# A change to a kernel

A Trainium2 kernel in raw Bass. Each change is traced through the code before it is run; then its result is given, and at the end why.

## The inputs

From the reference program:

~~~python
kernel_name = 'mk_cond_seq_d1_seqx_r4_61c717'
~~~

The reference program's inputs, by name, type and shape:

~~~text
x: float32 [128, 64, 256]
cond_2048: float32 [128, 512]
mask_BxSx1_fk1: float32 [128, 64, 1]
L0_cond_ln_w: float32 [256]
L0_cond_ln_b: float32 [256]
L0_cond_Wq: float32 [256, 256]
L0_cond_bq: float32 [256]
L0_cond_Wk: float32 [256, 256]
L0_cond_bk: float32 [256]
L0_cond_Wv: float32 [256, 256]
L0_cond_bv: float32 [256]
L0_cond_W_emb: float32 [512, 512]
L0_cond_b_emb: float32 [512]
L0_cond_ln2_w: float32 [256]
L0_cond_ln2_b: float32 [256]
L0_cond_W_out: float32 [256, 256]
L0_cond_b_out: float32 [256]
~~~

## The kernel

This version passes the check below. Parts that the changes do not touch are left out, as marked.

~~~python
import numpy as np
import concourse.bass as bass
from concourse import mybir
from contextlib import ExitStack
def build_layer(nc, x, cond_t, columns_in, b_qvk, mask_rows, wq, wk, wv, w_emb, w_out, b_out, out):
    fp32 = mybir.dt.float32
    f32r = mybir.dt.float32r
    ALU = mybir.AluOpType
    ACT = mybir.ActivationFunctionType
    AX = mybir.AxisListType
    P = 128
    ROWS, D = x.shape
    BATCH, SEQ = mask_rows.shape
    HEADS = 8
    DH = D // HEADS
    C = D // P
    HC = HEADS // C
    GT = 512
    G = ROWS // GT
    T = GT // P
    GB = GT // SEQ
    E = cond_t.shape[0]
    EC = E // P
    AW = DH + 1
    EPS = 1e-5
    ctx = ExitStack()
    with ctx:
        def sb(name, shape, dt=fp32):
            return ctx.enter_context(nc.sbuf_tensor(name, shape, dt))
        def sem(name):
            return ctx.enter_context(nc.semaphore(name))
        x_all = sb("x_all", [P, G, T * D])
# ... lines 33 to 36 left out
        w_o_hi = sb("w_o_hi", [P, C, D], f32r)
        w_o_lo = sb("w_o_lo", [P, C, D], f32r)
        bo_all = sb("bo_all", [P, D])
        ident = sb("ident", [P, P])
        mod_scale = sb("mod_scale", [P, C, BATCH])
        mod_shift = sb("mod_shift", [P, C, BATCH])
# ... lines 43 to 45 left out
        neg_half = sb("neg_half", [P, T])
# ... lines 47 to 66 left out
        q_s = sb("q_s", [P, 2, T, D])
        v_s = sb("v_s", [P, 2, T, HEADS, AW])
        e_k = sb("e_k", [P, T, D])
        kv = sb("kv", [P, GB, C, AW])
        rk = sb("rk", [P, 2, GB // 2, C])
        q_t = sb("q_t", [P, C, GT])
        rq = sb("rq", [P, T * C, HC])
        y_s = sb("y_s", [P, T, D])
        ystat = sb("ystat", [P, T, 6])
        ymv = sb("ymv", [P, T, 2])
        yr = sb("yr", [P, 4, T])
        z_s = sb("z_s", [P, C, GT])
        th = sb("th", [P, C, GT])
        h_s = sb("h_s", [P, C, GT])
        h_hi = sb("h_hi", [P, C, GT], f32r)
        h_lo = sb("h_lo", [P, C, GT], f32r)
# ... lines 83 to 88 left out
        def bank(name):
            return ctx.enter_context(nc.psum_tensor(name, [P, 512], fp32))
        by = ctx.enter_context(nc.psum_tensor("by", [P, HC, 512], fp32))
        be = [by[:, 0, :], by[:, 1, :]]
        bt = [by[:, 2, :], by[:, 3, :]]
        bk_ = [bank("bk0"), bank("bk1")]
        bv_ = [bank("bv0"), bank("bv1")]
# ... lines 96 to 128 left out
        lo_d = sem("lo_d")
# ... lines 130 to 134 left out
        v_d = sem("v_d")
        qmax_d = sem("qmax_d")
        qsub_d = sem("qsub_d")
        qexp_d = sem("qexp_d")
        ekt_d = sem("ekt_d")
        ek_d = sem("ek_d")
        att_d = sem("att_d")
        rk_d = sem("rk_d")
        kv_d = sem("kv_d")
        eqt_d = sem("eqt_d")
        qt_d = sem("qt_d")
        y_d = sem("y_d")
        rq_d = sem("rq_d")
        ys_d = sem("ys_d")
        ystat_d = sem("ystat_d")
        ymv_d = sem("ymv_d")
        yve_d = sem("yve_d")
        yr_d = sem("yr_d")
        yhat_d = sem("yhat_d")
        yt_d = sem("yt_d")
        zs_d = sem("zs_d")
        z_d = sem("z_d")
        th_d = sem("th_d")
        h_d = sem("h_d")
        hhi_d = sem("hhi_d")
        hlo_d = sem("hlo_d")
        xb_d = sem("xb_d")
        o_d = sem("o_d")
        res_d = sem("res_d")
        block = ctx.enter_context(nc.Block())
        def wait(eng, s, n):
            if isinstance(n, int) and n <= 0:
                return
            eng.wait_ge(s, n)
        def wait_apart(eng, s, n):
            wait(eng, s, n)
            if not isinstance(n, int):
                eng.nop(nofuse=True)
        def steps(eng, body, after_first=None):
            def at(i):
                body(i, i % 2, i + 1 < G, 0 <= i < G, 0 <= i - 1 < G, 0 <= i - 2 < G)
            at(-1)
            if after_first:
                after_first()
            for i in (0, 1, 2):
                at(i)
            with eng.Fori(1, G // 2 - 1) as turn:
                body(2 * turn + 1, 1, True, True, True, True)
                body(2 * turn + 2, 0, True, True, True, True)
            for i in range(G - 1, G + 2):
                at(i)
        def last_step(i):
            return isinstance(i, int) and i == G + 1
        def last_y(i):
            return isinstance(i, int) and i == G
        def shift(eng, g, c):
            z = z_s[:, c, :].rearrange("p (b s) -> p b s", s=SEQ)
            return eng.tensor_tensor(z, z, mod_shift[:, c, span(g, GB)].unsqueeze(2).broadcast_to([P, GB, SEQ]),
                                     ALU.add)
        def h_low(eng, c):
            return eng.tensor_tensor(h_lo[:, c, :], h_s[:, c, :], h_hi[:, c, :].bitcast(fp32), ALU.subtract)
        x_h = x.rearrange("(g t p) d -> g p t d", t=T, p=P)
        o_h = out.rearrange("(g t p) d -> g p t d", t=T, p=P)
        def group_of(tensor, g):
            return tensor[:, g:g + 1, :] if isinstance(g, int) else tensor[:, bass.ds(g, 1), :]
        def span(g, n):
            return slice(g * n, g * n + n) if isinstance(g, int) else bass.ds(g * n, n)
        @block.sync
        def _(sp):
# ... lines 204 to 213 left out
            def store(g):
                wait(sp, res_d, 2 * g + 2)
                sp.dma_start(o_h[span(g, 1)].rearrange("g p t d -> p (g t) d"),
                             group_of(x_all, g).rearrange("p g (t d) -> p (g t) d", t=T)).then_inc(stored, 16)
            def body(i, par, N, F, B, O):
                if N and not (isinstance(i, int) and i < 1):
                    wait(sp, xstat_d, 4 * i)
                    load_x(i + 1, 1 - par)
                if O and not (isinstance(i, int) and i < 3):
                    store(i - 3)
            steps(sp, body)
# ... lines 225 to 231 left out
        def _(pool):
# ... lines 233 to 243 left out
            def select(g, parity):
                wait(pool, k_d, 2 * g - 2)
                nc.gpsimd.tensor_copy(sel[:, parity, :],
                                      pick[:, span(g, 1)].broadcast_to([P, P])).then_inc(sel_d, 1)
            def body(i, par, N, F, B, O):
                if O and not last_step(i):
                    g = i - 2
                    if isinstance(g, int) and g == 0:
                        pool.wait_ge(mod_ready, C)
                    for c in range(C):
                        wait(pool, zs_d, 2 * g + c + 1)
                        shift(nc.gpsimd, g, c).then_inc(z_d, 1)
# ... lines 256 to 269 left out
                if O and not last_step(i):
                    g = i - 2
                    for c in range(C):
                        wait(pool, hhi_d, 2 * g + c + 1)
                        wait(pool, o_d, 2 * g)
                        h_low(nc.gpsimd, c).then_inc(hlo_d, 1)
                if B:
                    g = i - 1
                    wait(pool, yhat_d, 4 * g)
                    wait(pool, yve_d, 2 * g + 2)
                    nc.gpsimd.tensor_tensor(yr[:, 1, :], yr[:, 0, :], neg_half[:, :], ALU.pow).then_inc(yr_d, 1)
                    wait(pool, yr_d, 2 * g + 1)
                    nc.gpsimd.tensor_tensor(yr[:, 3, :], yr[:, 2, :], yr[:, 1, :], ALU.mult).then_inc(yr_d, 1)
                    wait_apart(pool, yr_d, 2 * g + 2)
                    for t in range(T) if not last_y(i) else (0, 1):
                        nc.gpsimd.tensor_scalar(y_s[:, t, :], y_s[:, t, :], yr[:, 1, t:t + 1], yr[:, 3, t:t + 1],
                                                ALU.mult, ALU.add).then_inc(yhat_d, 1)
# ... lines 287 to 294 left out
            steps(pool, body)
        @block.scalar
        def _(act):
# ... lines 298 to 314 left out
            def body(i, par, N, F, B, O):
# ... lines 316 to 320 left out
                if B:
                    g = i - 1
                    for e in range(2):
                        wait(act, ekt_d, 2 * g + e + 1)
                        wait(act, att_d, g)
                        nc.scalar.activation(e_k[:, 2 * e:2 * e + 2, :].rearrange("p t d -> p (t d)"), be[e][:, :],
                                             ACT.Copy).then_inc(ek_d, 1)
                if B:
                    g = i - 1
                    for e in range(2):
                        wait(act, qsub_d, 4 * g + 2 * e + 2)
                        q2 = q_s[:, 1 - par, 2 * e:2 * e + 2, :].rearrange("p t d -> p (t d)")
                        nc.scalar.activation(q2, q2, ACT.Exp).then_inc(qexp_d, 1)
# ... lines 334 to 337 left out
                if B:
                    g = i - 1
                    wait(act, y_d, g)
                    for c in range(C):
                        wait(act, eqt_d, 2 * g + c + 1)
                        nc.scalar.activation(q_t[:, c, :], bt[c][:, :], ACT.Copy).then_inc(qt_d, 1)
                if O:
                    g = i - 2
                    for c in range(C):
                        wait(act, z_d, 2 * g + c + 1)
                        wait(act, h_d, 2 * g)
                        nc.scalar.activation(th[:, c, :], z_s[:, c, :], ACT.Tanh, scale=0.5).then_inc(th_d, 1)
# ... lines 350 to 357 left out
                if O:
                    g = i - 2
                    for c in range(C):
                        wait(act, h_d, 2 * g + c + 1)
                        wait(act, o_d, 2 * g)
                        nc.scalar.activation(h_hi[:, c, :], h_s[:, c, :], ACT.Copy).then_inc(hhi_d, 1)
# ... lines 364 to 375 left out
                if B and last_y(i):
                    g = i - 1
                    wait(act, yr_d, 2 * g + 2)
                    for t in (2, 3):
                        nc.scalar.activation(y_s[:, t, :], y_s[:, t, :], ACT.Identity, scale=yr[:, 1, t:t + 1],
                                             bias=yr[:, 3, t:t + 1]).then_inc(yhat_d, 1)
            act.wait_ge(small_in, 16)
            steps(act, body)
        @block.vector
        def _(dve):
# ... lines 386 to 466 left out
            def z_scaled(g):
                for c in range(C):
                    wait(dve, yt_d, 2 * g + c + 1)
                    wait(dve, h_d, 2 * g)
                    nc.vector.tensor_tensor(
                        z_s[:, c, :].rearrange("p (b s) -> p b s", s=SEQ),
                        be[c][:, :].rearrange("p (b s) -> p b s", s=SEQ),
                        mod_scale[:, c, span(g, GB)].unsqueeze(2).broadcast_to([P, GB, SEQ]),
                        ALU.mult).then_inc(zs_d, 1)
                    if isinstance(g, int) and last_step(g + 2):
                        wait(dve, zs_d, 2 * g + c + 1)
                        shift(nc.vector, g, c).then_inc(z_d, 1)
            def body(i, par, N, F, B, O):
# ... lines 480 to 502 left out
                if B:
                    g = i - 1
                    wait(dve, att_d, g + 1)
                    wait(dve, kv_d, 2 * g)
                    sums = [be[e][:, 0:GB // 2 * C * AW].rearrange("p (b c n) -> p b c n", c=C, n=AW)
                            for e in range(2)]
                    for e in range(2):
                        nc.vector.reciprocal(rk[:, e, :, :], sums[e][:, :, :, DH]).then_inc(rk_d, 1)
                    wait(dve, y_d, g)
                    for e in range(2):
                        wait(dve, rk_d, 2 * g + e + 1)
                        nc.vector.tensor_tensor(
                            kv[:, e:GB:2, :, :], sums[e],
                            rk[:, e, :, :].unsqueeze(3).broadcast_to([P, GB // 2, C, AW]),
                            ALU.mult).then_inc(kv_d, 1)
                if O:
                    g = i - 2
                    for c in range(C):
                        wait(dve, th_d, 2 * g + c + 1)
                        wait(dve, hlo_d, 2 * g)
                        nc.vector.scalar_tensor_tensor(h_s[:, c, :], th[:, c, :], 1.0, z_s[:, c, :],
                                                       ALU.add, ALU.mult).then_inc(h_d, 1)
                    if last_step(i):
                        for c in range(C):
                            wait(dve, hhi_d, 2 * g + c + 1)
                            wait(dve, o_d, 2 * g)
                            h_low(nc.vector, c).then_inc(hlo_d, 1)
                if F:
                    q_tiles(i, par, (0, 1))
                if B:
                    g = i - 1
                    y_of = by[:, :, 0:T * C * AW].rearrange("p h (j n) -> p j h n", n=AW)
                    TC = T * C // 2
                    wait(dve, yt_d, 2 * g)
                    wait(dve, ys_d, 2 * g)
                    wait(dve, yr_d, 2 * g)
                    wait(dve, y_d, g + 1)
                    nc.vector.reciprocal(rq[:, :, :], y_of[:, :, :, DH]).then_inc(rq_d, 1)
                    wait(dve, rq_d, g + 1)
                    for n in range(2):
                        half = slice(n * TC, n * TC + TC)
                        nc.vector.tensor_tensor(
                            y_s[:, 2 * n:2 * n + 2, :].rearrange("p t (c h d) -> p (t c) h d", c=C, h=HC),
                            y_of[:, half, :, 0:DH],
                            rq[:, half, :].unsqueeze(3).broadcast_to([P, TC, HC, DH]),
                            ALU.mult).then_inc(ys_d, 1)
                    for t in range(T):
                        wait(dve, ys_d, 2 * g + t // 2 + 1)
                        nc.vector.bn_stats(ystat[:, t, :], y_s[:, t, :]).then_inc(ystat_d, 1)
                    for t in range(T):
                        wait_apart(dve, ystat_d, 4 * g + t + 1)
                        nc.vector.bn_aggr(ymv[:, t, :], ystat[:, t, :]).then_inc(ymv_d, 1)
                    wait(dve, yhat_d, 4 * g)
                    wait_apart(dve, ymv_d, 4 * g + 4)
                    nc.vector.tensor_scalar(yr[:, 0, :], ymv[:, :, 1], 1.0, EPS, ALU.mult, ALU.add).then_inc(yve_d, 1)
                    nc.vector.tensor_scalar(yr[:, 2, :], ymv[:, :, 0], -1.0, None, ALU.mult).then_inc(yve_d, 1)
# ... lines 559 to 562 left out
                if O:
                    g = i - 2
                    wait(dve, xb_d, g + 1)
                    for e in range(2):
                        wait(dve, o_d, 2 * g + e + 1)
                        xg = group_of(x_all, g)[:, :, 2 * e * D:2 * e * D + 2 * D].rearrange("p g n -> p (g n)")
                        nc.vector.tensor_tensor(xg, bv_[e][:, :], xg, ALU.add).then_inc(res_d, 1)
            fold_and_mask()
            steps(dve, body, weights_k_o)
        @block.tensor
        def _(pe):
            def mm(dst, lhsT, rhs, start, stop):
                return nc.tensor.matmul(dst, lhsT, rhs, start=start, stop=stop)
# ... lines 576 to 619 left out
            def y_transposed(g, B):
                wait(pe, yhat_d, 4 * g + 4)
                for c in range(C):
                    if B:
                        wait(pe, ek_d, 2 * g + c + 3)
                    for t in range(T):
                        last = nc.tensor.transpose(be[c][:, t * P:t * P + P], y_s[:, t, c * P:c * P + P],
                                                   ident[:, :])
                    last.then_inc(yt_d, 1)
            def body(i, par, N, F, B, O):
# ... lines 630 to 660 left out
                if B:
                    g = i - 1
                    wait(pe, qexp_d, 2 * g + 2)
                    for c in range(C):
                        wait(pe, lo_d, 2 * (g + 1) + c + 1 if F else 2 * G)
                        for t in range(T):
                            last = nc.tensor.transpose(bt[c][:, t * P:t * P + P], q_s[:, 1 - par, t, c * P:c * P + P],
                                                       ident[:, :])
                        last.then_inc(eqt_d, 1)
                if B:
                    g = i - 1
                    wait(pe, ek_d, 2 * g + 2)
                    wait(pe, zs_d, 2 * g)
                    wait_apart(pe, v_d, 4 * g + 4)
                    for b in range(GB):
                        t, e = b // 2, b % 2
                        rows = slice(e * SEQ, e * SEQ + SEQ)
                        for c in range(C):
                            col = (t * C + c) * AW
                            for h in range(HC):
                                ch = c * P + h * DH
                                last = mm(be[e][h * DH:h * DH + DH, col:col + AW], e_k[rows, t, ch:ch + DH],
                                          v_s[rows, 1 - par, t, c * HC + h, :], True, True)
                    last.then_inc(att_d, 1)
# ... lines 685 to 690 left out
                if B:
                    g = i - 1
                    wait(pe, kv_d, 2 * g + 2)
                    wait(pe, qt_d, 2 * g + 2)
                    for b in range(GB):
                        t, e = b // 2, b % 2
                        for c in range(C):
                            col = (t * C + c) * AW
                            for h in range(HC):
                                rows = slice(h * DH, h * DH + DH)
                                last = mm(by[e * SEQ:e * SEQ + SEQ, h, col:col + AW],
                                          q_t[rows, c, b * SEQ:b * SEQ + SEQ], kv[rows, b, c, :], True, True)
                    last.then_inc(y_d, 1)
# ... lines 704 to 706 left out
                if O:
                    g = i - 2
                    wait(pe, hhi_d, 2 * g + 2)
                    for e in range(2):
                        wait(pe, qsub_d, 4 * i + e + 1 if F else 4 * G)
                        if not F:
                            wait(pe, res_d, 2 * g + e - 1)
                        for t in (2 * e, 2 * e + 1):
                            tok = slice(t * P, t * P + P)
                            dst = bv_[e][:, (t % 2) * D:(t % 2) * D + D]
                            for c in range(C):
                                mm(dst, h_hi[:, c, tok], w_o_hi[:, c, :], c == 0, False)
                                mm(dst, h_hi[:, c, tok], w_o_lo[:, c, :], False, False)
                            if t == 0:
                                wait(pe, hlo_d, 2 * g + 2)
                            for c in range(C):
                                last = mm(dst, h_lo[:, c, tok], w_o_hi[:, c, :], False, c == C - 1)
                        last.then_inc(o_d, 1)
            steps(pe, body)
_ARGS = ["x", "cond_t", "columns_in", "b_qvk", "mask_rows", "wq", "wk", "wv", "w_emb", "w_out", "b_out"]
def kernel(x, cond_2048, mask_BxSx1_fk1, L0_cond_ln_w, L0_cond_ln_b, L0_cond_Wq, L0_cond_bq, L0_cond_Wk, L0_cond_bk,
# ... lines 728 to 732 left out
    P = 128
# ... lines 734 to 743 left out
    for name, a in zip(_ARGS, arrays):
        a = np.ascontiguousarray(a)
        feed[f"in_{name}"] = a
        args.append(nc.dram_tensor(f"in_{name}", a.shape, mybir.dt.from_np(a.dtype), kind="ExternalInput").ap())
    out = nc.dram_tensor("out_0", (b * s, d), mybir.dt.float32, kind="ExternalOutput").ap()
# ... lines 749 to 752 left out
~~~

## The check

Each version is built for the chip and then run in the instruction-level simulator with its race detector on. The run must end, and the outputs must be finite and agree with the reference within bounds. A version can fail by a data race, a semaphore race, a deadlock, NaN or inf, wrong values, a read of memory that it has not written, or a refusal by the build. The simulator fills memory that was never written with NaN and refuses most reads of bytes that still belong to an earlier tile.

## Change 1, to the kernel above

~~~diff
--- before.py
+++ after.py
@@ -170,7 +170,7 @@
             wait(eng, s, n)
             if not isinstance(n, int):
                 eng.nop(nofuse=True)
-        def steps(eng, body, after_first=None):
+        def steps(eng, body, tail, after_first=None):
             def at(i):
                 body(i, i % 2, i + 1 < G, 0 <= i < G, 0 <= i - 1 < G, 0 <= i - 2 < G)
             at(-1)
@@ -181,18 +181,36 @@
             with eng.Fori(1, G // 2 - 1) as turn:
                 body(2 * turn + 1, 1, True, True, True, True)
                 body(2 * turn + 2, 0, True, True, True, True)
-            for i in range(G - 1, G + 2):
-                at(i)
-        def last_step(i):
-            return isinstance(i, int) and i == G + 1
-        def last_y(i):
-            return isinstance(i, int) and i == G
-        def shift(eng, g, c):
-            z = z_s[:, c, :].rearrange("p (b s) -> p b s", s=SEQ)
-            return eng.tensor_tensor(z, z, mod_shift[:, c, span(g, GB)].unsqueeze(2).broadcast_to([P, GB, SEQ]),
-                                     ALU.add)
-        def h_low(eng, c):
-            return eng.tensor_tensor(h_lo[:, c, :], h_s[:, c, :], h_hi[:, c, :].bitcast(fp32), ALU.subtract)
+            at(G - 1)
+            tail()
+        LA, LB = G - 1, G
+        def half(s):
+            return isinstance(s, int) and s >= LA
+        def size(s):
+            return T // 2 if half(s) else T
+        def tile0(s):
+            return T * LA + T // 2 * (s - LA) if half(s) else T * s
+        def part(s):
+            return T // 2 if half(s) and s == LB else 0
+        def free(s):
+            return min(s, LA) if half(s) else s
+        def toks(s):
+            return slice(part(s) * P, (part(s) + size(s)) * P)
+        def of_batches(mod, s, c):
+            n = 2 * size(s)
+            first = 2 * tile0(s)
+            b = slice(first, first + n) if isinstance(s, int) else bass.ds(first, n)
+            return mod[:, c, b].unsqueeze(2).broadcast_to([P, n, SEQ])
+        def shift(eng, s, c):
+            z = z_s[:, c, toks(s)].rearrange("p (b s) -> p b s", s=SEQ)
+            return eng.tensor_tensor(z, z, of_batches(mod_shift, s, c), ALU.add)
+        def h_low(eng, s, c):
+            n = toks(s)
+            return eng.tensor_tensor(h_lo[:, c, n], h_s[:, c, n], h_hi[:, c, n].bitcast(fp32), ALU.subtract)
+        def yt_bank(s, c):
+            if half(s):
+                return (be if s == LA else bt)[c]
+            return bk_[c] if isinstance(s, int) and s == LA - 1 else be[c]
         x_h = x.rearrange("(g t p) d -> g p t d", t=T, p=P)
         o_h = out.rearrange("(g t p) d -> g p t d", t=T, p=P)
         def group_of(tensor, g):
@@ -221,7 +239,10 @@
                     load_x(i + 1, 1 - par)
                 if O and not (isinstance(i, int) and i < 3):
                     store(i - 3)
-            steps(sp, body)
+            def tail():
+                store(G - 3)
+                store(G - 2)
+            steps(sp, body, tail)
             for e in range(2):
                 sp.wait_ge(res_d, 2 * (G - 1) + e + 1)
                 sp.dma_start(o_h[G - 1][:, 2 * e:2 * e + 2, :],
@@ -241,18 +262,35 @@
             nc.gpsimd.tensor_tensor(pick[:, :], ident[:, 0:G], ident[:, 32:32 + G], ALU.add).then_inc(pick_d, 1)
             pool.wait_ge(pick_d, 1)
             pool.memset(v_s[:, :, :, :, DH:AW], 1.0).then_inc(pool_init, 1)
+            def shifts(s):
+                for c in range(C):
+                    wait(pool, zs_d, 2 * s + c + 1)
+                    shift(nc.gpsimd, s, c).then_inc(z_d, 1)
+            def h_lows(s):
+                for c in range(C):
+                    wait(pool, hhi_d, 2 * s + c + 1)
+                    wait(pool, o_d, 2 * free(s))
+                    h_low(nc.gpsimd, s, c).then_inc(hlo_d, 1)
+            def normalise(s, own):
+                n = slice(part(s), part(s) + size(s))
+                wait(pool, yhat_d, 4 * free(s))
+                wait(pool, yve_d, 2 * s + 2)
+                nc.gpsimd.tensor_tensor(yr[:, 1, n], yr[:, 0, n], neg_half[:, n], ALU.pow).then_inc(yr_d, 1)
+                wait(pool, yr_d, 2 * s + 1)
+                nc.gpsimd.tensor_tensor(yr[:, 3, n], yr[:, 2, n], yr[:, 1, n], ALU.mult).then_inc(yr_d, 1)
+                wait_apart(pool, yr_d, 2 * s + 2)
+                for t in own:
+                    nc.gpsimd.tensor_scalar(y_s[:, t, :], y_s[:, t, :], yr[:, 1, t:t + 1], yr[:, 3, t:t + 1],
+                                            ALU.mult, ALU.add).then_inc(yhat_d, 1)
             def select(g, parity):
                 wait(pool, k_d, 2 * g - 2)
                 nc.gpsimd.tensor_copy(sel[:, parity, :],
                                       pick[:, span(g, 1)].broadcast_to([P, P])).then_inc(sel_d, 1)
             def body(i, par, N, F, B, O):
-                if O and not last_step(i):
-                    g = i - 2
-                    if isinstance(g, int) and g == 0:
+                if O:
+                    if isinstance(i, int) and i == 2:
                         pool.wait_ge(mod_ready, C)
-                    for c in range(C):
-                        wait(pool, zs_d, 2 * g + c + 1)
-                        shift(nc.gpsimd, g, c).then_inc(z_d, 1)
+                    shifts(i - 2)
                 if N:
                     g = i + 1
                     if isinstance(g, int) and g == 0:
@@ -267,23 +305,10 @@
                     wait_apart(pool, xr_d, 4 * g + 3)
                     nc.gpsimd.tensor_scalar(xr[:, 3, :], xr[:, 2, :], -1.0, 1.0, ALU.mult, ALU.add).then_inc(xr_d, 1)
                     select(g, 1 - par)
-                if O and not last_step(i):
-                    g = i - 2
-                    for c in range(C):
-                        wait(pool, hhi_d, 2 * g + c + 1)
-                        wait(pool, o_d, 2 * g)
-                        h_low(nc.gpsimd, c).then_inc(hlo_d, 1)
+                if O:
+                    h_lows(i - 2)
                 if B:
-                    g = i - 1
-                    wait(pool, yhat_d, 4 * g)
-                    wait(pool, yve_d, 2 * g + 2)
-                    nc.gpsimd.tensor_tensor(yr[:, 1, :], yr[:, 0, :], neg_half[:, :], ALU.pow).then_inc(yr_d, 1)
-                    wait(pool, yr_d, 2 * g + 1)
-                    nc.gpsimd.tensor_tensor(yr[:, 3, :], yr[:, 2, :], yr[:, 1, :], ALU.mult).then_inc(yr_d, 1)
-                    wait_apart(pool, yr_d, 2 * g + 2)
-                    for t in range(T) if not last_y(i) else (0, 1):
-                        nc.gpsimd.tensor_scalar(y_s[:, t, :], y_s[:, t, :], yr[:, 1, t:t + 1], yr[:, 3, t:t + 1],
-                                                ALU.mult, ALU.add).then_inc(yhat_d, 1)
+                    normalise(i - 1, range(T))
                 if F:
                     g = i
                     if isinstance(g, int) and g == 0:
@@ -292,7 +317,13 @@
                     xg = group_of(x_all, g).rearrange("p g (t d) -> p (g t) d", t=T)
                     nc.gpsimd.tensor_tensor(xg, xg, bo_all[:, :].unsqueeze(1).broadcast_to([P, T, D]),
                                             ALU.add).then_inc(xb_d, 1)
-            steps(pool, body)
+            def tail():
+                shifts(LA - 1)
+                normalise(LA, (0,))
+                h_lows(LA - 1)
+                normalise(LB, (2,))
+                h_lows(LA)
+            steps(pool, body, tail)
         @block.scalar
         def _(act):
             act.dma_start(small[:, :], columns_in).then_inc(small_in, 16)
@@ -312,6 +343,46 @@
                                      bqv[t][:, D:2 * D].rearrange("p (h d) -> p h d", d=DH), ACT.Copy,
                                      scale=mask_c[:, i * T + t:i * T + t + 1] if isinstance(i, int)
                                      else mask_c[:, bass.ds(i * T + t, 1)]).then_inc(v_d, 1)
+            def exp_k_copied(g):
+                for e in range(2):
+                    wait(act, ekt_d, 2 * g + e + 1)
+                    wait(act, att_d, g)
+                    nc.scalar.activation(e_k[:, 2 * e:2 * e + 2, :].rearrange("p t d -> p (t d)"), be[e][:, :],
+                                         ACT.Copy).then_inc(ek_d, 1)
+            def exp_q(g, parity):
+                for e in range(2):
+                    wait(act, qsub_d, 4 * g + 2 * e + 2)
+                    q2 = q_s[:, parity, 2 * e:2 * e + 2, :].rearrange("p t d -> p (t d)")
+                    nc.scalar.activation(q2, q2, ACT.Exp).then_inc(qexp_d, 1)
+            def q_copied(g):
+                wait(act, y_d, g)
+                for c in range(C):
+                    wait(act, eqt_d, 2 * g + c + 1)
+                    nc.scalar.activation(q_t[:, c, :], bt[c][:, :], ACT.Copy).then_inc(qt_d, 1)
+            def normalise(s, own):
+                wait(act, yr_d, 2 * s + 2)
+                for t in own:
+                    nc.scalar.activation(y_s[:, t, :], y_s[:, t, :], ACT.Identity, scale=yr[:, 1, t:t + 1],
+                                         bias=yr[:, 3, t:t + 1]).then_inc(yhat_d, 1)
+            def z_channels(s):
+                for c in range(C):
+                    wait(act, yt_d, 2 * s + c + 1)
+                    for b in range(2 * size(s)):
+                        to = slice(part(s) * P + b * SEQ, part(s) * P + b * SEQ + SEQ)
+                        n = 2 * tile0(s) + b
+                        z = nc.scalar.activation(z_s[:, c, to], yt_bank(s, c)[:, b * SEQ:b * SEQ + SEQ], ACT.Identity,
+                                                 scale=mod_scale[:, c, n:n + 1], bias=mod_shift[:, c, n:n + 1])
+                    z.then_inc(z_d, 1)
+            def tanh_z(s):
+                for c in range(C):
+                    wait(act, z_d, 2 * s + c + 1)
+                    wait(act, h_d, 2 * free(s))
+                    nc.scalar.activation(th[:, c, toks(s)], z_s[:, c, toks(s)], ACT.Tanh, scale=0.5).then_inc(th_d, 1)
+            def h_high(s):
+                for c in range(C):
+                    wait(act, h_d, 2 * s + c + 1)
+                    wait(act, o_d, 2 * free(s))
+                    nc.scalar.activation(h_hi[:, c, toks(s)], h_s[:, c, toks(s)], ACT.Copy).then_inc(hhi_d, 1)
             def body(i, par, N, F, B, O):
                 if F:
                     for c in range(C):
@@ -319,34 +390,16 @@
                         wait(act, qv_d, 4 * i)
                         nc.scalar.activation(xt_hi[:, c, :], bt[c][:, :], ACT.Copy).then_inc(hi_d, 1)
                 if B:
-                    g = i - 1
-                    for e in range(2):
-                        wait(act, ekt_d, 2 * g + e + 1)
-                        wait(act, att_d, g)
-                        nc.scalar.activation(e_k[:, 2 * e:2 * e + 2, :].rearrange("p t d -> p (t d)"), be[e][:, :],
-                                             ACT.Copy).then_inc(ek_d, 1)
-                if B:
-                    g = i - 1
-                    for e in range(2):
-                        wait(act, qsub_d, 4 * g + 2 * e + 2)
-                        q2 = q_s[:, 1 - par, 2 * e:2 * e + 2, :].rearrange("p t d -> p (t d)")
-                        nc.scalar.activation(q2, q2, ACT.Exp).then_inc(qexp_d, 1)
+                    exp_k_copied(i - 1)
+                    exp_q(i - 1, 1 - par)
                 if F:
                     for c in range(C):
                         wait(act, ksub_d, 2 * i + c + 1)
                         nc.scalar.activation(k_t[:, par, c, :], k_t[:, par, c, :], ACT.Exp).then_inc(kexp_d, 1)
                 if B:
-                    g = i - 1
-                    wait(act, y_d, g)
-                    for c in range(C):
-                        wait(act, eqt_d, 2 * g + c + 1)
-                        nc.scalar.activation(q_t[:, c, :], bt[c][:, :], ACT.Copy).then_inc(qt_d, 1)
+                    q_copied(i - 1)
                 if O:
-                    g = i - 2
-                    for c in range(C):
-                        wait(act, z_d, 2 * g + c + 1)
-                        wait(act, h_d, 2 * g)
-                        nc.scalar.activation(th[:, c, :], z_s[:, c, :], ACT.Tanh, scale=0.5).then_inc(th_d, 1)
+                    tanh_z(i - 2)
                 if F:
                     if isinstance(i, int) and i == 0:
                         act.wait_ge(emb_done, 1)
@@ -356,11 +409,7 @@
                     v_tile(i, par, 0)
                     v_tile(i, par, 1)
                 if O:
-                    g = i - 2
-                    for c in range(C):
-                        wait(act, h_d, 2 * g + c + 1)
-                        wait(act, o_d, 2 * g)
-                        nc.scalar.activation(h_hi[:, c, :], h_s[:, c, :], ACT.Copy).then_inc(hhi_d, 1)
+                    h_high(i - 2)
                 if N:
                     g = i + 1
                     wait(act, xr_d, 4 * g + 4)
@@ -373,14 +422,21 @@
                 if F:
                     v_tile(i, par, 2)
                     v_tile(i, par, 3)
-                if B and last_y(i):
-                    g = i - 1
-                    wait(act, yr_d, 2 * g + 2)
-                    for t in (2, 3):
-                        nc.scalar.activation(y_s[:, t, :], y_s[:, t, :], ACT.Identity, scale=yr[:, 1, t:t + 1],
-                                             bias=yr[:, 3, t:t + 1]).then_inc(yhat_d, 1)
+            def tail():
+                exp_k_copied(G - 1)
+                exp_q(G - 1, 1)
+                q_copied(G - 1)
+                tanh_z(LA - 1)
+                normalise(LA, (1,))
+                h_high(LA - 1)
+                tanh_z(LA)
+                normalise(LB, (3,))
+                h_high(LA)
+                z_channels(LB)
+                tanh_z(LB)
+                h_high(LB)
             act.wait_ge(small_in, 16)
-            steps(act, body)
+            steps(act, body, tail)
         @block.vector
         def _(dve):
             done = [0]
@@ -464,18 +520,78 @@
                     nc.vector.tensor_tensor(q_s[:, par, t, :].rearrange("p (h d) -> p h d", d=DH), q[t],
                                             qmax[:, t, :].unsqueeze(2).broadcast_to([P, HEADS, DH]),
                                             ALU.subtract).then_inc(qsub_d, 1)
-            def z_scaled(g):
-                for c in range(C):
-                    wait(dve, yt_d, 2 * g + c + 1)
-                    wait(dve, h_d, 2 * g)
+            y_of = by[:, :, 0:T * C * AW].rearrange("p h (j n) -> p j h n", n=AW)
+            TC = T * C // 2
+            def z_scaled(s):
+                n = 2 * size(s)
+                for c in range(C):
+                    wait(dve, yt_d, 2 * s + c + 1)
+                    wait(dve, h_d, 2 * free(s))
                     nc.vector.tensor_tensor(
-                        z_s[:, c, :].rearrange("p (b s) -> p b s", s=SEQ),
-                        be[c][:, :].rearrange("p (b s) -> p b s", s=SEQ),
-                        mod_scale[:, c, span(g, GB)].unsqueeze(2).broadcast_to([P, GB, SEQ]),
-                        ALU.mult).then_inc(zs_d, 1)
-                    if isinstance(g, int) and last_step(g + 2):
-                        wait(dve, zs_d, 2 * g + c + 1)
-                        shift(nc.vector, g, c).then_inc(z_d, 1)
+                        z_s[:, c, toks(s)].rearrange("p (b s) -> p b s", s=SEQ),
+                        yt_bank(s, c)[:, 0:n * SEQ].rearrange("p (b s) -> p b s", s=SEQ),
+                        of_batches(mod_scale, s, c), ALU.mult).then_inc(zs_d, 1)
+                    if half(s):
+                        wait(dve, zs_d, 2 * s + c + 1)
+                        shift(nc.vector, s, c).then_inc(z_d, 1)
+            def kv_scaled(g):
+                wait(dve, att_d, g + 1)
+                wait(dve, kv_d, 2 * g)
+                sums = [be[e][:, 0:GB // 2 * C * AW].rearrange("p (b c n) -> p b c n", c=C, n=AW)
+                        for e in range(2)]
+                for e in range(2):
+                    nc.vector.reciprocal(rk[:, e, :, :], sums[e][:, :, :, DH]).then_inc(rk_d, 1)
+                wait(dve, y_d, g)
+                for e in range(2):
+                    wait(dve, rk_d, 2 * g + e + 1)
+                    nc.vector.tensor_tensor(
+                        kv[:, e:GB:2, :, :], sums[e],
+                        rk[:, e, :, :].unsqueeze(3).broadcast_to([P, GB // 2, C, AW]),
+                        ALU.mult).then_inc(kv_d, 1)
+            def h_product(s):
+                for c in range(C):
+                    wait(dve, th_d, 2 * s + c + 1)
+                    wait(dve, hlo_d, 2 * free(s))
+                    nc.vector.scalar_tensor_tensor(h_s[:, c, toks(s)], th[:, c, toks(s)], 1.0, z_s[:, c, toks(s)],
+                                                   ALU.add, ALU.mult).then_inc(h_d, 1)
+            def h_lows(s):
+                for c in range(C):
+                    wait(dve, hhi_d, 2 * s + c + 1)
+                    wait(dve, o_d, 2 * free(s))
+                    h_low(nc.vector, s, c).then_inc(hlo_d, 1)
+            def y_sums(g):
+                wait(dve, yt_d, 2 * g)
+                wait(dve, ys_d, 2 * g)
+                wait(dve, yr_d, 2 * g)
+                wait(dve, y_d, g + 1)
+                nc.vector.reciprocal(rq[:, :, :], y_of[:, :, :, DH]).then_inc(rq_d, 1)
+                wait(dve, rq_d, g + 1)
+            def y_scaled(n):
+                part_of = slice(n * TC, n * TC + TC)
+                nc.vector.tensor_tensor(
+                    y_s[:, 2 * n:2 * n + 2, :].rearrange("p t (c h d) -> p (t c) h d", c=C, h=HC),
+                    y_of[:, part_of, :, 0:DH],
+                    rq[:, part_of, :].unsqueeze(3).broadcast_to([P, TC, HC, DH]),
+                    ALU.mult).then_inc(ys_d, 1)
+            def y_stats(s):
+                for t in range(size(s)):
+                    wait(dve, ys_d, (tile0(s) + t) // 2 + 1 if isinstance(s, int) else 2 * s + t // 2 + 1)
+                    nc.vector.bn_stats(ystat[:, part(s) + t, :], y_s[:, part(s) + t, :]).then_inc(ystat_d, 1)
+                for t in range(size(s)):
+                    wait_apart(dve, ystat_d, tile0(s) + t + 1)
+                    nc.vector.bn_aggr(ymv[:, part(s) + t, :], ystat[:, part(s) + t, :]).then_inc(ymv_d, 1)
+                n = slice(part(s), part(s) + size(s))
+                wait(dve, yhat_d, 4 * free(s))
+                wait_apart(dve, ymv_d, tile0(s) + size(s))
+                nc.vector.tensor_scalar(yr[:, 0, n], ymv[:, n, 1], 1.0, EPS, ALU.mult, ALU.add).then_inc(yve_d, 1)
+                nc.vector.tensor_scalar(yr[:, 2, n], ymv[:, n, 0], -1.0, None, ALU.mult).then_inc(yve_d, 1)
+            def residual(s):
+                wait(dve, xb_d, free(s) + 1)
+                for e in range(size(s) // 2):
+                    e = e + part(s) // 2
+                    wait(dve, o_d, 2 * free(s) + e + 1)
+                    xg = group_of(x_all, free(s))[:, :, 2 * e * D:2 * e * D + 2 * D].rearrange("p g n -> p (g n)")
+                    nc.vector.tensor_tensor(xg, bv_[e][:, :], xg, ALU.add).then_inc(res_d, 1)
             def body(i, par, N, F, B, O):
                 if F:
                     for c in range(C):
@@ -501,74 +617,40 @@
                 if N:
                     x_stats(i + 1, 1 - par)
                 if B:
-                    g = i - 1
-                    wait(dve, att_d, g + 1)
-                    wait(dve, kv_d, 2 * g)
-                    sums = [be[e][:, 0:GB // 2 * C * AW].rearrange("p (b c n) -> p b c n", c=C, n=AW)
-                            for e in range(2)]
-                    for e in range(2):
-                        nc.vector.reciprocal(rk[:, e, :, :], sums[e][:, :, :, DH]).then_inc(rk_d, 1)
-                    wait(dve, y_d, g)
-                    for e in range(2):
-                        wait(dve, rk_d, 2 * g + e + 1)
-                        nc.vector.tensor_tensor(
-                            kv[:, e:GB:2, :, :], sums[e],
-                            rk[:, e, :, :].unsqueeze(3).broadcast_to([P, GB // 2, C, AW]),
-                            ALU.mult).then_inc(kv_d, 1)
+                    kv_scaled(i - 1)
                 if O:
-                    g = i - 2
-                    for c in range(C):
-                        wait(dve, th_d, 2 * g + c + 1)
-                        wait(dve, hlo_d, 2 * g)
-                        nc.vector.scalar_tensor_tensor(h_s[:, c, :], th[:, c, :], 1.0, z_s[:, c, :],
-                                                       ALU.add, ALU.mult).then_inc(h_d, 1)
-                    if last_step(i):
-                        for c in range(C):
-                            wait(dve, hhi_d, 2 * g + c + 1)
-                            wait(dve, o_d, 2 * g)
-                            h_low(nc.vector, c).then_inc(hlo_d, 1)
+                    h_product(i - 2)
                 if F:
                     q_tiles(i, par, (0, 1))
                 if B:
-                    g = i - 1
-                    y_of = by[:, :, 0:T * C * AW].rearrange("p h (j n) -> p j h n", n=AW)
-                    TC = T * C // 2
-                    wait(dve, yt_d, 2 * g)
-                    wait(dve, ys_d, 2 * g)
-                    wait(dve, yr_d, 2 * g)
-                    wait(dve, y_d, g + 1)
-                    nc.vector.reciprocal(rq[:, :, :], y_of[:, :, :, DH]).then_inc(rq_d, 1)
-                    wait(dve, rq_d, g + 1)
-                    for n in range(2):
-                        half = slice(n * TC, n * TC + TC)
-                        nc.vector.tensor_tensor(
-                            y_s[:, 2 * n:2 * n + 2, :].rearrange("p t (c h d) -> p (t c) h d", c=C, h=HC),
-                            y_of[:, half, :, 0:DH],
-                            rq[:, half, :].unsqueeze(3).broadcast_to([P, TC, HC, DH]),
-                            ALU.mult).then_inc(ys_d, 1)
-                    for t in range(T):
-                        wait(dve, ys_d, 2 * g + t // 2 + 1)
-                        nc.vector.bn_stats(ystat[:, t, :], y_s[:, t, :]).then_inc(ystat_d, 1)
-                    for t in range(T):
-                        wait_apart(dve, ystat_d, 4 * g + t + 1)
-                        nc.vector.bn_aggr(ymv[:, t, :], ystat[:, t, :]).then_inc(ymv_d, 1)
-                    wait(dve, yhat_d, 4 * g)
-                    wait_apart(dve, ymv_d, 4 * g + 4)
-                    nc.vector.tensor_scalar(yr[:, 0, :], ymv[:, :, 1], 1.0, EPS, ALU.mult, ALU.add).then_inc(yve_d, 1)
-                    nc.vector.tensor_scalar(yr[:, 2, :], ymv[:, :, 0], -1.0, None, ALU.mult).then_inc(yve_d, 1)
+                    y_sums(i - 1)
+                    y_scaled(0)
+                    y_scaled(1)
+                    y_stats(i - 1)
                 if isinstance(i, int) and i == 0:
                     modulation()
                 if F:
                     q_tiles(i, par, (2, 3))
                 if O:
-                    g = i - 2
-                    wait(dve, xb_d, g + 1)
-                    for e in range(2):
-                        wait(dve, o_d, 2 * g + e + 1)
-                        xg = group_of(x_all, g)[:, :, 2 * e * D:2 * e * D + 2 * D].rearrange("p g n -> p (g n)")
-                        nc.vector.tensor_tensor(xg, bv_[e][:, :], xg, ALU.add).then_inc(res_d, 1)
+                    residual(i - 2)
+            def tail():
+                kv_scaled(G - 1)
+                z_scaled(LA - 1)
+                y_sums(G - 1)
+                y_scaled(0)
+                y_stats(LA)
+                y_scaled(1)
+                h_product(LA - 1)
+                y_stats(LB)
+                z_scaled(LA)
+                residual(LA - 1)
+                h_product(LA)
+                h_product(LB)
+                h_lows(LB)
+                residual(LA)
+                residual(LB)
             fold_and_mask()
-            steps(dve, body, weights_k_o)
+            steps(dve, body, tail, weights_k_o)
         @block.tensor
         def _(pe):
             def mm(dst, lhsT, rhs, start, stop):
@@ -617,15 +699,68 @@
                             last = nc.tensor.transpose(be[e][:, (t % 2) * D + c * P:(t % 2) * D + c * P + P],
                                                        k_t[:, 1 - par, c, t * P:t * P + P], ident[:, :])
                     last.then_inc(ekt_d, 1)
-            def y_transposed(g, B):
-                wait(pe, yhat_d, 4 * g + 4)
+            def y_transposed(s, B=False):
+                wait(pe, yhat_d, tile0(s) + size(s))
+                if isinstance(s, int) and s == LA - 1:
+                    pe.wait_ge(qsub_d, 4 * G)
+                if half(s):
+                    pe.wait_ge(ys_d, 2 * G)
                 for c in range(C):
                     if B:
-                        wait(pe, ek_d, 2 * g + c + 3)
+                        wait(pe, ek_d, 2 * s + c + 3)
+                    for t in range(size(s)):
+                        last = nc.tensor.transpose(yt_bank(s, c)[:, t * P:t * P + P],
+                                                   y_s[:, part(s) + t, c * P:c * P + P], ident[:, :])
+                    last.then_inc(yt_d, 1)
+            def q_transposed(g, parity, lo_done):
+                wait(pe, qexp_d, 2 * g + 2)
+                for c in range(C):
+                    wait(pe, lo_d, lo_done(c))
                     for t in range(T):
-                        last = nc.tensor.transpose(be[c][:, t * P:t * P + P], y_s[:, t, c * P:c * P + P],
+                        last = nc.tensor.transpose(bt[c][:, t * P:t * P + P], q_s[:, parity, t, c * P:c * P + P],
                                                    ident[:, :])
-                    last.then_inc(yt_d, 1)
+                    last.then_inc(eqt_d, 1)
+            def attention(g, parity, z_done):
+                wait(pe, ek_d, 2 * g + 2)
+                wait(pe, zs_d, z_done)
+                wait_apart(pe, v_d, 4 * g + 4)
+                for b in range(GB):
+                    t, e = b // 2, b % 2
+                    rows = slice(e * SEQ, e * SEQ + SEQ)
+                    for c in range(C):
+                        col = (t * C + c) * AW
+                        for h in range(HC):
+                            ch = c * P + h * DH
+                            last = mm(be[e][h * DH:h * DH + DH, col:col + AW], e_k[rows, t, ch:ch + DH],
+                                      v_s[rows, parity, t, c * HC + h, :], True, True)
+                last.then_inc(att_d, 1)
+            def y_product(g):
+                wait(pe, kv_d, 2 * g + 2)
+                wait(pe, qt_d, 2 * g + 2)
+                for b in range(GB):
+                    t, e = b // 2, b % 2
+                    for c in range(C):
+                        col = (t * C + c) * AW
+                        for h in range(HC):
+                            rows = slice(h * DH, h * DH + DH)
+                            last = mm(by[e * SEQ:e * SEQ + SEQ, h, col:col + AW],
+                                      q_t[rows, c, b * SEQ:b * SEQ + SEQ], kv[rows, b, c, :], True, True)
+                last.then_inc(y_d, 1)
+            def out_product(s, bank_free):
+                wait(pe, hhi_d, 2 * s + 2)
+                for e in range(part(s) // 2, (part(s) + size(s)) // 2):
+                    bank_free(e)
+                    for t in (2 * e, 2 * e + 1):
+                        tok = slice(t * P, t * P + P)
+                        dst = bv_[e][:, (t % 2) * D:(t % 2) * D + D]
+                        for c in range(C):
+                            mm(dst, h_hi[:, c, tok], w_o_hi[:, c, :], c == 0, False)
+                            mm(dst, h_hi[:, c, tok], w_o_lo[:, c, :], False, False)
+                        if t == part(s):
+                            wait(pe, hlo_d, 2 * s + 2)
+                        for c in range(C):
+                            last = mm(dst, h_lo[:, c, tok], w_o_hi[:, c, :], False, c == C - 1)
+                    last.then_inc(o_d, 1)
             def body(i, par, N, F, B, O):
                 if F:
                     for c in range(C):
@@ -659,29 +794,8 @@
                     if O and c == 0:
                         y_transposed(i - 2, B)
                 if B:
-                    g = i - 1
-                    wait(pe, qexp_d, 2 * g + 2)
-                    for c in range(C):
-                        wait(pe, lo_d, 2 * (g + 1) + c + 1 if F else 2 * G)
-                        for t in range(T):
-                            last = nc.tensor.transpose(bt[c][:, t * P:t * P + P], q_s[:, 1 - par, t, c * P:c * P + P],
-                                                       ident[:, :])
-                        last.then_inc(eqt_d, 1)
-                if B:
-                    g = i - 1
-                    wait(pe, ek_d, 2 * g + 2)
-                    wait(pe, zs_d, 2 * g)
-                    wait_apart(pe, v_d, 4 * g + 4)
-                    for b in range(GB):
-                        t, e = b // 2, b % 2
-                        rows = slice(e * SEQ, e * SEQ + SEQ)
-                        for c in range(C):
-                            col = (t * C + c) * AW
-                            for h in range(HC):
-                                ch = c * P + h * DH
-                                last = mm(be[e][h * DH:h * DH + DH, col:col + AW], e_k[rows, t, ch:ch + DH],
-                                          v_s[rows, 1 - par, t, c * HC + h, :], True, True)
-                    last.then_inc(att_d, 1)
+                    q_transposed(i - 1, 1 - par, lambda c: 2 * i + c + 1)
+                    attention(i - 1, 1 - par, 2 * (i - 1))
                 if F:
                     if isinstance(i, int) and i == 0:
                         emb_products()
@@ -689,40 +803,25 @@
                     qv_tile(i, 0)
                     qv_tile(i, 1)
                 if B:
-                    g = i - 1
-                    wait(pe, kv_d, 2 * g + 2)
-                    wait(pe, qt_d, 2 * g + 2)
-                    for b in range(GB):
-                        t, e = b // 2, b % 2
-                        for c in range(C):
-                            col = (t * C + c) * AW
-                            for h in range(HC):
-                                rows = slice(h * DH, h * DH + DH)
-                                last = mm(by[e * SEQ:e * SEQ + SEQ, h, col:col + AW],
-                                          q_t[rows, c, b * SEQ:b * SEQ + SEQ], kv[rows, b, c, :], True, True)
-                    last.then_inc(y_d, 1)
+                    y_product(i - 1)
                 if F:
                     qv_tile(i, 2)
                     qv_tile(i, 3)
+                    if isinstance(i, int) and i == G - 1:
+                        exp_k_transposed(i, 0)
                 if O:
-                    g = i - 2
-                    wait(pe, hhi_d, 2 * g + 2)
-                    for e in range(2):
-                        wait(pe, qsub_d, 4 * i + e + 1 if F else 4 * G)
-                        if not F:
-                            wait(pe, res_d, 2 * g + e - 1)
-                        for t in (2 * e, 2 * e + 1):
-                            tok = slice(t * P, t * P + P)
-                            dst = bv_[e][:, (t % 2) * D:(t % 2) * D + D]
-                            for c in range(C):
-                                mm(dst, h_hi[:, c, tok], w_o_hi[:, c, :], c == 0, False)
-                                mm(dst, h_hi[:, c, tok], w_o_lo[:, c, :], False, False)
-                            if t == 0:
-                                wait(pe, hlo_d, 2 * g + 2)
-                            for c in range(C):
-                                last = mm(dst, h_lo[:, c, tok], w_o_hi[:, c, :], False, c == C - 1)
-                        last.then_inc(o_d, 1)
-            steps(pe, body)
+                    out_product(i - 2, lambda e: wait(pe, qsub_d, 4 * i + e + 1))
+            def tail():
+                attention(G - 1, 1, 2 * LA - 2)
+                q_transposed(G - 1, 1, lambda c: 2 * G)
+                y_transposed(LA - 1)
+                y_product(G - 1)
+                y_transposed(LA)
+                out_product(LA - 1, lambda e: pe.wait_ge(res_d, 2 * (LA - 2) + e + 1))
+                y_transposed(LB)
+                out_product(LA, lambda e: pe.wait_ge(res_d, 2 * (LA - 1) + e + 1))
+                out_product(LB, lambda e: pe.wait_ge(res_d, 2 * (LA - 1) + e + 1))
+            steps(pe, body, tail)
 _ARGS = ["x", "cond_t", "columns_in", "b_qvk", "mask_rows", "wq", "wk", "wv", "w_emb", "w_out", "b_out"]
 def kernel(x, cond_2048, mask_BxSx1_fk1, L0_cond_ln_w, L0_cond_ln_b, L0_cond_Wq, L0_cond_bq, L0_cond_Wk, L0_cond_bk,
            L0_cond_Wv, L0_cond_bv, L0_cond_W_emb, L0_cond_b_emb, L0_cond_ln2_w, L0_cond_ln2_b, L0_cond_W_out,
~~~

### Trace

1. The diff, hunk by hunk.
- `steps` loses the trips i = G and G+1 and calls `tail()`. `LA`=G-1 and `LB`=G name the two halves of the last group, through `half/size/tile0/part/free/toks`. `yt_bank` selects be, bt or bk_.
- Sync: `tail` issues the stores of G-3 and G-2.
- Pool: `shifts`, `h_lows`, `normalise` and a tail (z_s, h_lo, yr, y_s; z_d, hlo_d, yr_d, yhat_d).
- Scalar: helpers, `z_channels` (bt to z_s, z_d) and a tail.
- Vector: helpers, a tail, and `h_lows(LB)` (hlo_d).
- Tensor: helpers, an early `exp_k_transposed(i, 0)` at i = G-1, and a tail; `attention` takes a new zs_d count.

2. Index functions. T=4 and SEQ=64 (`rows` e*SEQ covers 128 partitions). LA: size 2, tile0 4(G-1), part 0. LB: size 2, tile0 4(G-1)+2, part 2, free G-1. `of_batches` for a full group gives n=8 from 8s, as `span(g, GB)` did. For LB, `z_channels` uses n = 8(G-1)+4+b for b = 0..3, ending at 8G-1, inside BATCH. Its bt columns b*64 stay below 256, which two transposes fill. No index leaves its tensor.

3. Does the early `exp_k_transposed(G-1, 0)` read the right slot? It reads `k_t[:, 1 - par]`, so slot 1, and G-1 is odd because `steps` pairs odd and even trips. It writes be, which holds y of G-2. The waits inside that helper are left out, so nothing is concluded about that overwrite.

4. Does `attention(G-1, 1, 2 * LA - 2)` wait for too little? The count 2(G-2) covers z of groups 0..G-3. Group G-2 now goes through bk_, so be carries no later z data. The ek_d wait for 2G covers the exp_k copies. The count is right.

5. bk_ as the target for G-2: `pe.wait_ge(qsub_d, 4 * G)` covers the q reads, and `attention` earlier waited for v_d 4G. `q_transposed(G-1)` overwrites bt, which held y of G-2. Its qexp_d 2G needs qsub_d of tiles 2 and 3, which Vector issues after both `y_scaled` of G-2. The Trainium skill states that the Vector and Scalar queues are strict FIFO, so that read is past.

6. y_product(G-1) writes be and bt. `y_sums` waits for y_d G and for yt_d 2(G-1), so y_s of G-2 has been transposed. `y_transposed(LA)` writes be only after ys_d 2G, that is after both `y_scaled` reads. `y_transposed(LB)` writes bt under the same wait. Bank reuse holds.

7. Vector counts. ys_d for LA: (4LA+t)//2+1 = 2LA+1 for t = 0, 1; for LB it is 2LA+2. ystat_d and ymv_d run 4LA+1..4LA+2, then 4LA+3..4LA+4. yve_d and yr_d step by two per half. `y_stats(LB)` writes yr columns 2:4 while Pool may read columns 0:2, which are disjoint.

8. yhat_d has two writers. PE for LA waits for 4LA+2, meant to be Pool tile 0 and Scalar tile 1. Could Pool tile 2 stand in for tile 1? Pool runs `h_lows(LA-1)` first, which waits for hhi_d; Scalar issues that `h_high` after `normalise(LA, (1,))`. So tile 1 precedes tile 2. Scalar tile 3 follows `tanh_z(LA)`, which needs z of LA, hence the LA transposes. Substitution is excluded by those chains.

9. z_d has three writers. Pool makes LA-1. Vector's `z_scaled(LA)` waits for h_d 2LA, reached only after tanh consumed z_d of LA-1. Scalar's `z_channels(LB)` follows `tanh_z(LA)`, whose wait is z_d 2LA+c+1 up to 2LA+2. Each batch is ordered after the last.

10. hlo_d has two writers: Pool `h_lows(LA-1)`, `h_lows(LA)` and Vector `h_lows(LB)`. PE in `out_product(LA)` does `wait(pe, hlo_d, 2 * s + 2)`, i.e. 2LA+2, then reads h_lo tiles 0 and 1. Base value after LA-1 is 2LA. Can Vector's two increments for LB arrive before Pool's two for LA?
- Vector path: `h_product(LB)` waits for th_d 2LB+c+1 and `hlo_d, 2 * free(s)`. With free(LB)=LA this is 2LA, met by `h_lows(LA-1)` alone. `h_lows(LB)` waits for hhi_d 2LB+c+1 and o_d 2LA, the latter from `out_product(LA-1)`.
- Scalar path to hhi_d of LB: `h_high(LA)`, `z_channels(LB)` (yt_d 2LB+c+1), `tanh_z(LB)`, and `h_high(LB)` with o_d 2LA. None waits for hlo_d.
- PE path to yt_d of LB: `y_transposed(LB)` comes before `out_product(LA)` and needs yhat_d 4G. Pool's share of that is `normalise(LB, (2,))`, which Pool issues before `h_lows(LA)`. So it proves nothing about `h_lows(LA)`.
No chain leads from Pool's `h_lows(LA)` to Vector's `h_lows(LB)`.

11. Comparison with the old text: `wait(dve, hlo_d, 2 * g)` at g = G-1 required every Pool h_low before Vector's increments. There Pool's last batch was G-2. Now Pool also does LA, while the wait for LB stays at 2LA. The ordering wait therefore stops one batch short: hlo_d can climb from 2LA to 2LA+2 through Vector's pair, or one from each engine, and PE would read h_lo of LA unwritten by Pool. In typical timing Pool's two subtractions come long before LB reaches Vector, so values would likely be right, but the wait can be met by different increments.

12. Remaining semaphores. hhi_d, th_d and h_d have one writer each. o_d: LA gives 2LA+1, LB gives 2LA+2. `residual(LB)` uses e=1 and o_d 2LA+2; the sync waits of res_d 2(G-1)+e+1 match. `out_product(LB)` covers t = 2, 3 in bv1 after res_d 2(LA-1)+2; its start flags fall in a bank whose earlier groups are finished.

13. Deadlock? Vector: kv_scaled, z_scaled(G-2), y_sums, y_stats(LA), h_product(G-2), y_stats(LB), z_scaled(LA), residual(G-2), h_product(LA). Each needs PE, Pool or Scalar work standing earlier in those tails. Scalar's `tanh_z(LA)` before tile 3 needs only LA transposes. PE's `y_transposed(LB)` after `out_product(LA-1)` needs hlo_d 2LA, available. No cycle appears.

14. Weighing. Bank moves and indices close, with the waits inside `exp_k_transposed` unseen. The fault that stands is hlo_d: two engines increment it unordered while PE waits for an intermediate value. The forecast is a semaphore race report on hlo_d, with the associated h_lo data race as the alternative form.

Verdict before the run: it fails with a semaphore race (chance of passing: 10 in 100).

### Result

The version failed with a semaphore race.

~~~text
SemaphoreRace: DVE (I-1877) increments semaphore 164:hlo_d from 32 to 33 and is not ordered after PE (I-3518)'s wait for it >= 32, which can be met by Pool (I-475) (incremented it to 31), Pool (I-478) (incremented it to 32) and also by Pool (I-475) (incremented it to 31) and this update: on hardware the wait may pass after either.
~~~

## Trying a fix

Step 10 found this fault. With G = 16, so LA = 15, PE's wait for 32 is `out_product(LA)`; Pool's 31 and 32 are `h_lows(LA)`, and DVE's 33 opens `h_lows(LB)`. Vector must wait for Pool's pair first, most narrowly at that helper's head.

~~~diff
--- before.py
+++ after.py
@@ -556,4 +556,5 @@
                                                    ALU.add, ALU.mult).then_inc(h_d, 1)
             def h_lows(s):
+                wait(dve, hlo_d, 2 * s)
                 for c in range(C):
                     wait(dve, hhi_d, 2 * s + c + 1)
~~~

For LB the new wait is hlo_d 32, reachable only through both Pool increments, so Vector's 33 and 34 follow everything PE's wait counts. Pool's `h_lows(LA)` needs `h_high(LA)`, `out_product(LA-1)` and `y_stats(LB)`, none of which needs Vector's later `h_lows(LB)`, so no cycle forms. The printed yhat_d and z_d chains hold. What remains is a fault hidden after this point, or wrong values at the end. Chance of passing: 88 in 100.

The patched version passed the check.

The run confirms that holding Vector at the head of `h_lows(LB)` ends the report and that the tail still completes with values in bounds; on a chip it was not run. This cures the fault. It gives up only the overlap of Vector's LB subtractions with Pool's LA subtractions. Raising `hlo_d, 2 * free(s)` to `2 * s` in `h_product` would also serve by the printed waits, but would hold the LB product too; it was not run.

## Why change 1 failed

An increment that a wait did not count is safe when it is ordered after that wait, or after the increments the wait counted; Vector's first one for LB was ordered after neither. In the passing kernel, `wait(dve, hlo_d, 2 * g)` at g = G-1 covered Pool's last batch, which was then G-2.

The Trainium skill's architecture overview says that engines run in parallel and synchronise only through semaphores, so a chip could read stale `h_lo` too, though usual timing may hide it (not run).

The trace in hindsight. Steps 10 and 11 decided it: they name `hlo_d`, the intermediate value, the short wait and the case of "one from each engine" that the message reports. Step 11's other case, Vector's pair alone meeting the wait, is not named by the message. Step 3 left `exp_k_transposed` open, and step 5's claim on the q reads rests on left-out lines; the patched version keeps both arrangements and passes. It also keeps the `yhat_d` waits as they were, which agrees with the chains of step 8. Step 13 is wrong that `tanh_z(LA)` "needs only LA transposes": it also waits for `h_d` 2LA from `h_product(LA-1)`, and its z comes from `z_scaled(LA)`, which Vector issues after `y_stats(LB)`. None of these needs tile 3, so the finding of no cycle stands.

To carry over. When a change gives one engine another batch of increments on a semaphore that a second engine also increments, recheck each `wait_ge` for an intermediate value: every increment that it does not count, and that could stand in for one that it does count, must be ordered after that wait, or after the increments that it does count. A guarding wait on the second engine that covers the first engine's new last batch is one way.
